# A change to a kernel

A Trainium2 kernel in Tile for eight cores. Each change is traced through the code before it is run; then its result is given, and at the end why.

## The inputs

From the reference program:

~~~python
kernel_name = 'mk_xattn_ffn_d1_seqx_r4_3fc444'
~~~

The reference program's inputs, by name, type and shape, before any split over the cores:

~~~text
x: bfloat16 [128, 128, 256]
ctx_1024: bfloat16 [128, 128, 256]
L0_xattn_Wq: bfloat16 [256, 256]
L0_xattn_Wk: bfloat16 [256, 256]
L0_xattn_Wv: bfloat16 [256, 256]
L0_xattn_lambda_q1: bfloat16 [8]
L0_xattn_lambda_q2: bfloat16 [8]
L0_xattn_lambda_k1: bfloat16 [8]
L0_xattn_lambda_k2: bfloat16 [8]
L0_ffn_gate_w: bfloat16 [16, 256]
L0_ffn_w_gate: bfloat16 [16, 256, 128]
L0_ffn_w_up: bfloat16 [16, 256, 128]
L0_ffn_w_down: bfloat16 [16, 128, 256]
L0_ffn_ws_gate: bfloat16 [256, 128]
L0_ffn_ws_up: bfloat16 [256, 128]
L0_ffn_ws_down: bfloat16 [128, 256]
~~~

## The kernel

This version passes the check below.

~~~python
from collections import deque
import concourse.bass as bass
import concourse.tile as tile
from concourse import mybir
from concourse.replica_groups import CoreAddress, get_dma_mask_from_physical, logical_to_physical_core_id
BF = mybir.dt.bfloat16
F16 = mybir.dt.float16
F32 = mybir.dt.float32
U32 = mybir.dt.uint32
I32 = mybir.dt.int32
ACT = mybir.ActivationFunctionType
ALU = mybir.AluOpType
AX = mybir.AxisListType
P = 128
NB = 16
D = 256
NE = 16
GROUPS = [[2 * g, 2 * g + 1] for g in range(8)]
R_LO = 1e-30
CHUNKS = [list(range(0, 7)), list(range(7, 16))]
def input_shard_spec():
    s = ("core_a", "core_b", "hbm")
    return {"x": (s, None, None), "ctx_1024": (s, None, None)}
def to_rank0(arm):
    phys = logical_to_physical_core_id(arm.logical - arm.logical % 8, arm.pa.node_id)
    a = CoreAddress.from_physical(phys)
    return a.pnc, a.rid, get_dma_mask_from_physical(arm.pa.phys, phys)
def kernel(tc, ins, outs):
    nc = tc.nc
    out = outs[0]
    x_in, ctx_in = ins["x"], ins["ctx_1024"]
    from contextlib import ExitStack
    with ExitStack() as es:
        ET = mybir.EngineType
        es.enter_context(tc.manual_schedule(engines={ET.PE, ET.Activation, ET.DVE, ET.Pool}))
        cp = es.enter_context(tc.tile_pool(name="const", bufs=1))
        pp = es.enter_context(tc.tile_pool(name="persist", bufs=1))
        wk = es.enter_context(tc.tile_pool(name="work", bufs=2))
        es_att = ExitStack()
        dp = es.enter_context(tc.tile_pool(name="dram", bufs=1, space=bass.MemoryType.DRAM))
        ps_sc = es.enter_context(tc.tile_pool(name="ps_sc", bufs=4, space=bass.MemoryType.PSUM))
        ps_av = es.enter_context(tc.tile_pool(name="ps_av", bufs=2, space=bass.MemoryType.PSUM))
        ps_ms = es.enter_context(tc.tile_pool(name="ps_ms", bufs=2, space=bass.MemoryType.PSUM))
        ap_ = es_att.enter_context(tc.tile_pool(name="attn", bufs=1))
        wa = es_att.enter_context(tc.tile_pool(name="wattn", bufs=2))
        def ms(name, dt=F32, parts=P):
            return ps_ms.tile([parts, 512 if dt == F32 else 1024], dt, tag="ms", name=name)
        x_sb = pp.tile([P, NB, D], BF, name="x_sb")
        ctx_sb = ap_.tile([P, NB, D], BF, name="ctx_sb")
        wnat = {nm: ap_.tile([P, 2, D], BF, name="nat" + nm) for nm in ("Wq", "Wk", "Wv")}
        def ldx(gi, qx_, qc_):
            lo, hi = GROUPS[gi][0], GROUPS[gi][-1] + 1
            qx_.dma_start(x_sb[:, lo:hi, :], x_in[lo:hi].rearrange("b t d -> t b d"))
            qc_.dma_start(ctx_sb[:, lo:hi, :], ctx_in[lo:hi].rearrange("b t d -> t b d"))
        def ldw(nm, q):
            q.dma_start(wnat[nm][:], ins["L0_xattn_" + nm][:, :].rearrange("(c p) i -> p c i", p=P))
        ldx(0, nc.sync, nc.scalar)
        ldw("Wq", nc.sync)
        ldw("Wk", nc.scalar)
        ldw("Wv", nc.sync)
        lv = ap_.tile([P, 4, 8], BF, name="lv")
        for i, nm in enumerate(("lambda_q1", "lambda_k1", "lambda_q2", "lambda_k2")):
            nc.scalar.dma_start(lv[:, i, :], ins["L0_xattn_" + nm].rearrange("(o n) -> o n", o=1).to_broadcast([P, 8]))
        ldx(1, nc.sync, nc.sync)
        ldx(2, nc.sync, nc.sync)
        gnat = ap_.tile([NE, D], BF, name="gnat")
        nc.sync.dma_start(gnat[:], ins["L0_ffn_gate_w"][:, :])
        wgu = [cp.tile([P, NE + 1, 2, P], BF, name=f"wgu{z}") for z in range(2)]
        wd = cp.tile([P, NE + 1, D], BF, name="wd")
        wd_warm = wnat["Wq"][:, 0, :]
        ones = cp.tile([P, P], BF, name="ones")
        nc.vector.memset(ones[:], 1.0)
        onesh = cp.tile([P, P], F16, name="onesh")
        nc.vector.memset(onesh[:], 1.0)
        ident = cp.tile([P, P], BF, name="ident")
        nc.gpsimd.affine_select(ident[:], ones[:], pattern=[[1, P]], compare_op=ALU.is_equal, fill=0.0, base=0, channel_multiplier=-1)
        identh = cp.tile([P, P], F16, name="identh")
        nc.gpsimd.affine_select(identh[:], onesh[:], pattern=[[1, P]], compare_op=ALU.is_equal, fill=0.0, base=0, channel_multiplier=-1)
        mh = cp.tile([P, 4], F32, name="mh")
        nc.vector.memset(mh[:], -0.5)
        Va = ap_.tile([P, 8, NE, 17], BF, name="Va")
        nc.vector.memset(Va[:, :, :, 16:17], 1.0)
        Qx = [pp.tile([P, 8, 2, 256], BF, name=f"Qx{i}") for i in range(3)]
        nc.vector.memset(Qx[0][:], 0.0)
        nc.gpsimd.memset(Qx[1][:], 0.0)
        nc.vector.memset(Qx[2][:], 0.0)
        su = cp.tile([P, P], BF, name="su")
        lti = cp.tile([NE, NE], BF, name="lti")
        io = cp.tile([P, NE], F32, name="io")
        iot = cp.tile([NE, 40], F32, name="iot")
        zt = cp.tile([P, D], F16, name="zt")
        jm = cp.tile([P, 8], F32, name="jm")
        WT = {}
        def wtrans(nm):
            wt = cp.tile([P, 2, D], BF, name="T" + nm)
            pt = ms("ptw", BF)
            for kk in range(2):
                for c in range(2):
                    nc.tensor.transpose(pt[:, kk * D + c * P:kk * D + (c + 1) * P], wnat[nm][:, c, kk * P:(kk + 1) * P], ident[:])
            if nm == "Wv":
                nc.vector.tensor_copy(wt[:].rearrange("p k d -> p (k d)"), pt[:, 0:512])
            else:
                nc.scalar.copy(
                    wt[:].rearrange("p k (g i j) -> p (k g) i j", i=8, j=8),
                    pt[:, 0:512].rearrange("p (g j i) -> p g i j", i=8, j=8))
            WT[nm] = wt
        def late_setup():
            nc.vector.memset(zt[:], 0.0)
            nc.gpsimd.affine_select(su[:], ones[:], pattern=[[1, P]], compare_op=ALU.is_gt, fill=0.0, base=0, channel_multiplier=-1)
            yield
            nc.gpsimd.affine_select(lti[:], ones[0:NE, 0:NE], pattern=[[1, NE]], compare_op=ALU.is_ge, fill=0.0, base=0, channel_multiplier=-1)
            nc.gpsimd.iota(io[:], pattern=[[1, NE]], base=0, channel_multiplier=0, allow_small_or_imprecise_dtypes=True)
            nc.gpsimd.iota(iot[:], pattern=[[P, 40]], base=0, channel_multiplier=0, allow_small_or_imprecise_dtypes=True)
            nc.vector.reduce_sum(jm[:], ident[:].rearrange("p (a j) -> p j a", j=8), axis=AX.X)
            yield
        def late_loads():
            hold = lambda ap: nc.gpsimd.memset(ap, 0.0)
            for gi in range(3, len(GROUPS)):
                b0 = GROUPS[gi][0]
                hold(x_sb[0:1, b0, 0:1])
                hold(ctx_sb[0:1, b0, 0:1])
                ldx(gi, nc.sync, nc.sync)
                yield from rest(3)
            for h in range(2):
                for z, nm in ((0, "w_gate"), (1, "w_up")):
                    yield from rest(3)
                    hold(wgu[z][0:1, 8 * h, 0, 0:1])
                    nc.sync.dma_start(wgu[z][:, 8 * h:8 * h + 8, :, :].rearrange("p e c m -> p e (c m)"), ins["L0_ffn_" + nm][8 * h:8 * h + 8].rearrange("e (p c) m -> p e (c m)", c=2))
                yield from rest(3)
                hold(wd[0:1, 8 * h, 0:1])
                nc.sync.dma_start(wd[:, 8 * h:8 * h + 8, :], ins["L0_ffn_w_down"][8 * h:8 * h + 8].rearrange("e m h -> m e h"))
            yield from rest(2)
            for t in (wgu[0][0:1, NE, 0, 0:1], wgu[1][0:1, NE, 0, 0:1], wd[0:1, NE, 0:1]):
                hold(t)
            nc.sync.dma_start(wgu[0][:, NE, :, :].rearrange("p c m -> p (c m)"), ins["L0_ffn_ws_gate"][:, :].rearrange("(p c) m -> p (c m)", c=2))
            nc.sync.dma_start(wgu[1][:, NE, :, :].rearrange("p c m -> p (c m)"), ins["L0_ffn_ws_up"][:, :].rearrange("(p c) m -> p (c m)", c=2))
            nc.sync.dma_start(wd[:, NE, :], ins["L0_ffn_ws_down"][:, :])
            for c2 in range(2):
                for q in range(0, TMs[c2], 8):
                    yield from rest(6)
                    n = min(8, TMs[c2] - q)
                    nc.gpsimd.dma_start(xsd[c2][P * q:P * (q + n), :].rearrange("(p s) d -> p s d", p=P), zt[:].unsqueeze(1).to_broadcast([P, n, D]))
        x1 = pp.tile([P, NB, D], F32, name="x1")
        xn2 = pp.tile([P, NB, D], F16, name="xn2")
        xn2T = pp.tile([P, 2, NB * P], F16, name="xn2T")
        ob = xn2[:].bitcast(BF)
        st1 = pp.tile([P, NB, 6], F32, name="st1")
        mv1 = pp.tile([P, NB, 2], F32, name="mv1")
        ve1 = pp.tile([P, NB], F32, name="ve1")
        nm1 = pp.tile([P, NB], F32, name="nm1")
        nm2 = pp.tile([P, NB], F32, name="nm2")
        rs1 = pp.tile([P, NB], F32, name="rs1")
        st2 = pp.tile([P, NB, 6], F32, name="st2")
        mv2 = pp.tile([P, NB, 2], F32, name="mv2")
        ve2 = pp.tile([P, NB], F32, name="ve2")
        rs2 = pp.tile([P, NB], F32, name="rs2")
        Rall = pp.tile([P, NB, 32], F32, name="Rall")
        lamn = cp.tile([P, 1], F32, name="lamn")
        gwT = cp.tile([P, 2, NE], BF, name="gwT")
        def small_setup():
            lp = ap_.tile([P, 2, 8], F32, name="lp")
            nc.vector.tensor_mul(lp[:, 0, :], lv[:, 0, :], lv[:, 1, :])
            nc.vector.tensor_mul(lp[:, 1, :], lv[:, 2, :], lv[:, 3, :])
            ls = ap_.tile([P, 2], F32, name="ls")
            nc.vector.reduce_sum(ls[:], lp[:], axis=AX.X)
            le = ap_.tile([P, 2], F32, name="le")
            nc.scalar.activation(le[:], ls[:], ACT.Exp)
            nc.vector.tensor_sub(lamn[:], le[:, 1:2], le[:, 0:1])
            nc.vector.tensor_scalar(lamn[:], lamn[:], -0.8, None, ALU.add)
            yield
            pt = ms("ptg", BF)
            for kk in range(2):
                nc.tensor.transpose(pt[:, kk * NE:(kk + 1) * NE], gnat[:].rearrange("p (d two) -> p two d", two=2)[:, kk, :], ident[0:NE, 0:NE])
            nc.vector.tensor_copy(gwT[:], pt[:, 0:2 * NE].rearrange("p (k e) -> p k e", k=2))
            yield
        G = {}
        live = [0]
        done = [-1]
        tail = [False]
        def acq(n=1):
            while live[0] + n > 2:
                yield
            live[0] += n
        def rel(n=1):
            live[0] -= n
        slots = {"t": 4, "c": 4, "g": 1, "sc": 4, "xn": 6, "av": 2}
        def take(k, n=1):
            while slots[k] < n:
                yield
            slots[k] -= n
        def drop():
            if not tail[0]:
                yield
                yield
            live[0] -= 1
            yield
        def rest(n):
            for _ in range(n):
                yield
        xnr = {}
        def ln(gi):
            grp = GROUPS[gi]
            n = len(grp)
            b0 = grp[0]
            gs = slice(b0, b0 + n)
            for b in grp:
                nc.vector.bn_stats(st1[:, b, :], x_sb[:, b, :])
                nc.vector.bn_aggr(mv1[:, b, :], st1[:, b, :])
                yield
            nc.vector.tensor_scalar(ve1[:, gs], mv1[:, gs, 1], 1e-5, None, ALU.add)
            if gi:
                yield from rest(2)
            nc.gpsimd.tensor_tensor(rs1[:, gs], ve1[:, gs], mh[:, 0:n], ALU.pow)
            yield from rest(3 if gi else 1)
            nc.vector.scalar_tensor_tensor(nm1[:, gs], mv1[:, gs, 0], -1.0, rs1[:, gs], ALU.mult, ALU.mult)
            yield from take("xn", 2)
            if gi:
                yield from rest(2)
            xns = []
            for b in grp:
                xn = wa.tile([P, D], F16, bufs=6, name="xn")
                (nc.vector if gi == 0 and b % 2 else nc.gpsimd).tensor_scalar(xn[:], x_sb[:, b, :], rs1[:, b:b + 1], nm1[:, b:b + 1], ALU.mult, ALU.add)
                xns.append(xn)
                yield
            if gi:
                yield from rest(4)
            xnr[gi] = xns
            yield
        def prep(gi):
            grp = GROUPS[gi]
            n = len(grp)
            b0 = grp[0]
            xT = wa.tile([P, 2, n * P], F16, tag="xT", name="xT")
            cT = wa.tile([P, 2, n * P], BF, tag="cT", name="cT")
            for h in range(0, n, 2):
                yield from acq()
                pt = ms("ptc", BF)
                for i in range(2):
                    for kk in range(2):
                        nc.tensor.transpose(pt[:, (kk * 2 + i) * P:(kk * 2 + i + 1) * P], ctx_sb[:, b0 + h + i, kk * P:(kk + 1) * P], ident[:])
                yield
                nc.vector.tensor_copy(cT[:, :, h * P:(h + 2) * P], pt[:, 0:512].rearrange("p (k t) -> p k t", k=2))
                yield from drop()
            while gi not in xnr:
                yield
            xns = xnr.pop(gi)
            for h in range(0, n, 2):
                yield from acq()
                pt = ms("ptx", F16)
                for i in range(2):
                    for kk in range(2):
                        nc.tensor.transpose(pt[:, (kk * 2 + i) * P:(kk * 2 + i + 1) * P], xns[h + i][:, kk * P:(kk + 1) * P], identh[:])
                yield
                nc.vector.tensor_copy(xT[:, :, h * P:(h + 2) * P], pt[:, 0:512].rearrange("p (k t) -> p k t", k=2))
                slots["xn"] += 2
                yield from drop()
            while done[0] < gi - 3:
                yield
            qx = Qx[gi % 3]
            QT = wa.tile([P, 2, n * P], BF, tag="QT", name="QT")
            KT = wa.tile([P, 2, n * P], BF, bufs=3, tag="KT", name="KT")
            for w, src, dst in ((WT["Wq"], xT, QT), (WT["Wk"], cT, KT)):
                yield from acq()
                pq = ms("pq").rearrange("p (c t) -> p c t", c=2)
                for c in range(2):
                    for kk in range(2):
                        nc.tensor.matmul(pq[:, c, 0:n * P], w[:, kk, c * P:(c + 1) * P], src[:, kk, :], start=(kk == 0), stop=(kk == 1))
                yield
                if gi == 0:
                    for c in range(2):
                        nc.vector.tensor_copy(dst[:, c, :], pq[:, c, 0:n * P])
                else:
                    nc.vector.tensor_copy(dst[:], pq[:, :, 0:n * P])
                yield from drop()
                if dst is QT:
                    for j in range(8):
                        (nc.scalar if gi == 0 and j % 2 else nc.sync).dma_start(qx[bass.ds(j, 16, step=8), j, :, :], QT[bass.ds(j, 16, step=8), :, :])
            for h in range(0, n, 2):
                yield from acq()
                pv = ms("pv")
                for i in range(2):
                    for kk in range(2):
                        nc.tensor.matmul(pv[:, i * D:(i + 1) * D], cT[:, kk, (h + i) * P:(h + i + 1) * P], WT["Wv"][:, kk, :], start=(kk == 0), stop=(kk == 1))
                yield
                for i in range(2):
                    nc.scalar.copy(Va[:, (b0 + h + i) % 8, :, 0:16], pv[:, i * D:(i + 1) * D].rearrange("p (h d) -> p h d", d=16))
                yield from drop()
            for bi, b in enumerate(grp):
                G[b] = (qx, KT, bi)
        cur = {}
        def scores(b, c, rr):
            qx, KT, bi = G[b]
            if c == 0 and rr == 0:
                cur[b] = (wa.tile([P, 32, P], BF, name="E"), wa.tile([P, 32, 16], F32, name="A"))
            E = cur[b][0]
            scs = []
            for r in range(2):
                sc = ps_sc.tile([P, 512], F32, tag="sc", name="sc")
                scs.append((r, sc))
                lo = 64 * r
                nc.tensor.matmul(
                    sc[:].rearrange("p (j t) -> p j t", j=4),
                    KT[lo:lo + 64, c, bi * P:(bi + 1) * P],
                    qx[lo:lo + 64, 4 * rr:4 * rr + 4, c, bi * P:(bi + 1) * P],
                    start=True, stop=True)
            for r, sc in scs:
                s0 = c * 16 + r * 8 + rr * 4
                nc.scalar.activation(E[:, s0:s0 + 4, :], sc[:].rearrange("p (j t) -> p j t", t=P), ACT.Exp, scale=0.35355339059327373)
        avt = {}
        def avs(b, c, rr):
            E, A = cur[b]
            va = Va[:, b % 8]
            if rr == 0:
                avt[b, c] = ps_av.tile([P, 512], F32, tag="av", name="av")
            av = avt[b, c][:, 0:272].rearrange("p (s d) -> p s d", d=17)
            for s in [*range(4 * rr, 4 * rr + 4), *range(8 + 4 * rr, 12 + 4 * rr)]:
                nc.tensor.matmul(av[:, s, :], E[:, c * 16 + s, :], va[:, c * 8 + s // 2, :], start=True, stop=True)
            nc.tensor.matmul(avt[b, c][:, 272:512], ident[:], wd_warm[:, 0:240], start=True, stop=True)
        def norm(b, c):
            A = cur[b][1]
            av = avt.pop((b, c))[:, 0:272].rearrange("p (s d) -> p s d", d=17)
            cs = slice(c * 16, c * 16 + 16)
            nc.vector.reciprocal(Rall[:, b, cs], av[:, :, 16])
            nc.vector.tensor_tensor(A[:, cs, :], av[:, :, 0:16], Rall[:, b, cs].unsqueeze(2).to_broadcast([P, 16, 16]), ALU.mult)
        posted = [-1]
        def post(b):
            A = cur.pop(b)[1]
            Av = A[:].rearrange("p (h two) d -> p h two d", two=2)
            yield
            t1 = wa.tile([P, 16, 16], F32, name="t1")
            nc.vector.scalar_tensor_tensor(t1[:], Av[:, :, 1, :], lamn[:, 0:1], Av[:, :, 0, :], ALU.mult, ALU.add)
            yield
            last = b >= NB - 2
            (nc.vector if last else nc.gpsimd).tensor_tensor(x1[:, b, :], t1[:].rearrange("p h d -> p (h d)"), x_sb[:, b, :], ALU.add)
            yield from rest(1 if last else 4)
            nc.vector.bn_stats(st2[:, b, :], x1[:, b, :])
            nc.vector.bn_aggr(mv2[:, b, :], st2[:, b, :])
            nc.vector.tensor_scalar(ve2[:, b:b + 1], mv2[:, b, 1:2], 1e-5, None, ALU.add)
            yield from rest(1 if last else 2)
            nc.gpsimd.tensor_tensor(rs2[:, b:b + 1], ve2[:, b:b + 1], mh[:, 0:1], ALU.pow)
            yield from rest(2 if last else 3)
            nc.vector.scalar_tensor_tensor(nm2[:, b:b + 1], mv2[:, b, 0:1], -1.0, rs2[:, b:b + 1], ALU.mult, ALU.mult)
            yield from rest(1)
            nc.gpsimd.tensor_scalar(xn2[:, b, :], x1[:, b, :], rs2[:, b:b + 1], nm2[:, b:b + 1], ALU.mult, ALU.add)
            yield from rest(2 if last else 4)
            yield from acq()
            pt = ms("pt2", F16)
            for kk in range(2):
                nc.tensor.transpose(pt[:, kk * P:(kk + 1) * P], xn2[:, b, :].rearrange("p (d two) -> p two d", two=2)[:, kk, :], identh[:])
            yield
            nc.vector.tensor_copy(xn2T[:, :, b * P:(b + 1) * P], pt[:, 0:256].rearrange("p (k t) -> p k t", k=2))
            posted[0] = b
            yield from drop()
        def slow_batch(i):
            one = lambda t: t[:, bass.ds(i, 1), :].rearrange("p a d -> p (a d)")
            sw = lambda shape, dt, name: wa.tile(shape, dt, bufs=1, name="slow_" + name)
            xn = sw([P, D], F16, "xn")
            nc.vector.tensor_scalar(xn[:], one(x_sb), rs1[:, bass.ds(i, 1)], nm1[:, bass.ds(i, 1)], ALU.mult, ALU.add)
            xTs, cTs = sw([P, 2, P], F16, "xT"), sw([P, 2, P], BF, "cT")
            for src, dst, dt, idn in ((xn[:], xTs, F16, identh), (one(ctx_sb), cTs, BF, ident)):
                pt = ms("slow_pt", dt)
                for kk in range(2):
                    nc.tensor.transpose(pt[:, kk * P:(kk + 1) * P], src[:, kk * P:(kk + 1) * P], idn[:])
                nc.vector.tensor_copy(dst[:].rearrange("p k t -> p (k t)"), pt[:, 0:256])
            QTs, KTs = sw([P, 2, P], BF, "QT"), sw([P, 2, P], BF, "KT")
            for w, src, dst in ((WT["Wq"], xTs, QTs), (WT["Wk"], cTs, KTs)):
                for c in range(2):
                    pq = ms("slow_pq")
                    for kk in range(2):
                        nc.tensor.matmul(pq[:, 0:P], w[:, kk, c * P:(c + 1) * P], src[:, kk, :], start=(kk == 0), stop=(kk == 1))
                    nc.vector.tensor_copy(dst[:, c, :], pq[:, 0:P])
            pv = ms("slow_pv")
            for kk in range(2):
                nc.tensor.matmul(pv[:, 0:D], cTs[:, kk, :], WT["Wv"][:, kk, :], start=(kk == 0), stop=(kk == 1))
            va = sw([P, NE, 17], BF, "va")
            nc.vector.memset(va[:], 1.0)
            nc.vector.tensor_copy(va[:, :, 0:16], pv[:, 0:D].rearrange("p (h d) -> p h d", d=16))
            A = wk.tile([P, 32, 16], F32, tag="sil", name="slow_A")
            for c in range(2):
                for r in range(4):
                    lo, s0, j0 = 64 * (r // 2), c * 16 + r * 4, 4 * (r % 2)
                    sc = ms("slow_sc")
                    qm = sw([P, 4, P], BF, "qm")
                    for j in range(4):
                        nc.vector.tensor_scalar(qm[:, j], QTs[:, c, :], jm[:, j0 + j:j0 + j + 1], None, ALU.mult)
                    for j in range(4):
                        nc.tensor.matmul(sc[:, j * P:(j + 1) * P], qm[lo:lo + 64, j, :], KTs[lo:lo + 64, c, :], start=True, stop=True)
                    scv = sc[:].rearrange("p (j k) -> p j k", j=4)
                    mx = sw([P, 4], F32, "mx")
                    nc.vector.reduce_max(mx[:], scv, axis=AX.X)
                    df = wk.tile([P, 4, P], F32, tag="sila", bufs=1, name="slow_df")
                    nc.vector.tensor_tensor(df[:], scv, mx[:].unsqueeze(2).to_broadcast([P, 4, P]), ALU.subtract)
                    e = sw([P, 4, P], BF, "e")
                    nc.scalar.activation(e[:], df[:], ACT.Exp, scale=0.35355339059327373)
                    pt = ms("slow_et", BF)
                    for j in range(4):
                        nc.tensor.transpose(pt[:, j * P:(j + 1) * P], e[:, j, :], ident[:])
                    eT = sw([P, 4, P], BF, "eT")
                    nc.vector.tensor_copy(eT[:].rearrange("p j t -> p (j t)"), pt[:, 0:512])
                    av = ms("slow_av")
                    for j in range(4):
                        nc.tensor.matmul(av[:, j * 17:(j + 1) * 17], eT[:, j, :], va[:, (s0 + j) // 2, :], start=True, stop=True)
                    avv = av[:, 0:68].rearrange("p (j d) -> p j d", d=17)
                    rc = sw([P, 4], F32, "rc")
                    nc.vector.reciprocal(rc[:], avv[:, :, 16])
                    nc.vector.tensor_tensor(A[:, s0:s0 + 4, :], avv[:, :, 0:16], rc[:].unsqueeze(2).to_broadcast([P, 4, 16]), ALU.mult)
            Av = A[:].rearrange("p (h two) d -> p h two d", two=2)
            t1 = sw([P, 16, 16], F32, "t1")
            nc.vector.scalar_tensor_tensor(t1[:], Av[:, :, 1, :], lamn[:, 0:1], Av[:, :, 0, :], ALU.mult, ALU.add)
            xr = t1[:].rearrange("p h d -> p (h d)")
            nc.vector.tensor_tensor(xr, xr, one(x_sb), ALU.add)
            nc.vector.tensor_copy(one(x1), xr)
            st, mv, sm = sw([P, 6], F32, "st"), sw([P, 2], F32, "mv"), sw([P, 3], F32, "sm")
            nc.vector.bn_stats(st[:], xr)
            nc.vector.bn_aggr(mv[:], st[:])
            nc.vector.tensor_scalar(sm[:, 0:1], mv[:, 1:2], 1e-5, None, ALU.add)
            nc.gpsimd.tensor_tensor(sm[:, 1:2], sm[:, 0:1], mh[:, 0:1], ALU.pow)
            nc.vector.scalar_tensor_tensor(sm[:, 2:3], mv[:, 0:1], -1.0, sm[:, 1:2], ALU.mult, ALU.mult)
            xn = sw([P, D], F16, "xn2")
            nc.vector.tensor_scalar(xn[:], xr, sm[:, 1:2], sm[:, 2:3], ALU.mult, ALU.add)
            nc.vector.tensor_copy(one(xn2), xn[:])
            pt = ms("slow_p2", F16)
            for kk in range(2):
                nc.tensor.transpose(pt[:, kk * P:(kk + 1) * P], xn[:].rearrange("p (d two) -> p two d", two=2)[:, kk, :], identh[:])
            nc.vector.tensor_copy(xn2T[:, :, bass.ds(i * P, P)], pt[:, 0:256].rearrange("p (k t) -> p k t", k=2))
        def guard(ci):
            bs = CHUNKS[ci]
            b0, nb = bs[0], len(bs)
            while posted[0] < bs[-1]:
                yield
            R = Rall[:, b0:b0 + nb, :].rearrange("p b s -> p (b s)")
            gd = pp.tile([P, 4], F32, name=f"gd{ci}")
            okb = pp.tile([P, 1], BF, name=f"okb{ci}")
            nc.vector.tensor_reduce(gd[:, 0:1], R, axis=AX.X, op=ALU.min)
            nc.vector.tensor_reduce(gd[:, 1:2], R, axis=AX.X, op=ALU.max)
            nc.vector.tensor_scalar(gd[:, 2:3], gd[:, 0:1], R_LO, None, ALU.is_ge)
            nc.vector.tensor_scalar(gd[:, 3:4], gd[:, 1:2], 1e30, None, ALU.is_le)
            nc.vector.tensor_tensor(okb[:], gd[:, 2:3], gd[:, 3:4], ALU.mult)
            yield from slack()
            yield from acq()
            pf = ms("pf")
            nc.tensor.matmul(pf[0:1, 0:1], okb[:], ones[:, 0:1], start=True, stop=True)
            yield
            fl = pp.tile([1, 1], I32, name=f"fl{ci}")
            nc.vector.tensor_scalar(fl[:], pf[0:1, 0:1], 127.5, None, ALU.is_lt)
            rel()
            yield from slack()
            yield from take("g")
            yield from acq(2)
            fv = nc.values_load(fl[0:1, 0:1], engines=[ET.PE, ET.Activation, ET.DVE, ET.Pool, ET.SP], min_val=0, max_val=1, skip_runtime_bounds_check_because="the result of a comparison is 0 or 1")
            with tc.If(fv > 0):
                with tc.For_i(b0, b0 + nb) as i:
                    slow_batch(i)
            rel(2)
            slots["g"] += 1
            guarded.append(ci)
            yield
        guarded = []
        tiled = []
        fin_b = set()
        def slack():
            yield
            if not finish[0]:
                yield
        finish = [False]
        def gate(ci):
            bs = CHUNKS[ci]
            nb = len(bs)
            L = pp.tile([P, nb, NE], F32, name=f"L{ci}")
            M8 = pp.tile([P, nb, 8], F32, name=f"M8{ci}")
            I8 = pp.tile([P, nb, 8], U32, name=f"I8{ci}")
            yield from guard(ci)
            yield from acq()
            pl = ms("pl")
            for i, b in enumerate(bs):
                for kk in range(2):
                    nc.tensor.matmul(pl[:, i * NE:(i + 1) * NE], xn2T[:, kk, b * P:(b + 1) * P], gwT[:, kk, :], start=(kk == 0), stop=(kk == 1))
            yield
            nc.vector.tensor_copy(L[:].rearrange("p b e -> p (b e)"), pl[:, 0:nb * NE])
            rel()
            for i in range(nb):
                nc.vector.max(M8[:, i, :], L[:, i, :])
                if i % 3 == 2:
                    yield
            for i in range(nb):
                nc.vector.max_index(I8[:, i, :], M8[:, i, :], L[:, i, :])
                if i % 3 == 2:
                    yield
            If = pp.tile([P, nb, 2], F32, name=f"If{ci}")
            nc.vector.tensor_copy(If[:], I8[:, :, 0:2])
            m1 = pp.tile([P, nb, NE], BF, name=f"m1{ci}")
            m2 = pp.tile([P, nb, NE], BF, name=f"m2{ci}")
            iob = io[:].unsqueeze(1).to_broadcast([P, nb, NE])
            for m, i in ((m1, 0), (m2, 1)):
                nc.vector.tensor_tensor(m[:], iob, If[:, :, i:i + 1].to_broadcast([P, nb, NE]), ALU.is_equal)
            G["m", ci] = (m1, m2)
            sg = pp.tile([P, nb, 2], F32, name=f"sg{ci}")
            G["w", ci] = sg
            G["M8", ci] = M8
            yield
        def weights(ci):
            sg, M8 = G["w", ci], G["M8", ci]
            nb = len(CHUNKS[ci])
            nc.vector.tensor_scalar(sg[:], M8[:, :, 0:2], -1.0, 80.0, ALU.mult, ALU.min)
            yield
            nc.scalar.activation(sg[:], sg[:], ACT.Exp)
            if ci == 1:
                tail[0] = True
            yield
            nc.vector.tensor_scalar(sg[:], sg[:], 1.0, None, ALU.add)
            nc.vector.reciprocal(sg[:], sg[:])
            sm = pp.tile([P, nb], F32, name=f"sm{ci}")
            nc.vector.tensor_tensor(sm[:], sg[:, :, 0], sg[:, :, 1], ALU.add)
            yield
            nc.vector.tensor_scalar(sm[:], sm[:], 1e-20, None, ALU.add)
            nc.vector.reciprocal(sm[:], sm[:])
            nc.vector.scalar_tensor_tensor(sg[:], sm[:].unsqueeze(2).to_broadcast([P, nb, 2]), 2.5, sg[:], ALU.mult, ALU.mult)
            weighted.append(ci)
            yield
        weighted = []
        def glu(mm, n, h):
            if tail[0]:
                yield from take("sc", 2)
                pg, pu = [ps_sc.tile([P, 512], F32, tag="sc", name=nm) for nm in ("pg", "pu")]
                mm(0, pg)
                mm(1, pu)
                yield
                s = wk.tile([P, 512], BF, tag="sil", name="sil")
                nc.scalar.activation(s[:, 0:n], pg[:, 0:n], ACT.Silu)
                yield
                nc.vector.tensor_tensor(h, s[:, 0:n], pu[:, 0:n], ALU.mult)
                slots["sc"] += 2
            else:
                yield from take("g")
                yield from acq()
                pg = ms("pg")
                mm(0, pg)
                yield
                s = wk.tile([P, 512], F32, tag="sil", name="th")
                nc.scalar.activation(s[:, 0:n], pg[:, 0:n], ACT.Tanh, scale=0.5)
                yield
                a = wk.tile([P, 512], F32, tag="sila", bufs=1, name="sila")
                nc.vector.scalar_tensor_tensor(a[:, 0:n], s[:, 0:n], 1.0, pg[:, 0:n], ALU.add, ALU.mult)
                rel()
                yield
                yield from acq()
                pu = ms("pu")
                mm(1, pu)
                yield
                nc.vector.scalar_tensor_tensor(h, a[:, 0:n], 0.5, pu[:, 0:n], ALU.mult, ALU.mult)
                rel()
                slots["g"] += 1
            yield
        def shared(ci, hsh):
            bs = CHUNKS[ci]
            for i in range(0, len(bs), 4):
                n = min(4, len(bs) - i) * P
                t0 = bs[i] * P
                def mm(z, pz):
                    for kk in range(2):
                        nc.tensor.matmul(pz[:, 0:n], wgu[z][:, NE, kk, :], xn2T[:, kk, t0:t0 + n], start=(kk == 0), stop=(kk == 1))
                yield from glu(mm, n, hsh[:, i * P:i * P + n])
        TMs = [2 * len(c) + 15 for c in CHUNKS[:2]]
        xsd, yd = [], []
        for ci in range(2):
            xsd.append(dp.tile([TMs[ci] * P, D], F16, name=f"xsd{ci}"))
            yd.append(dp.tile([TMs[ci] * P, D], BF, name=f"yd{ci}"))
        def par(gens, width):
            act = []
            gens = deque(gens)
            while gens or act:
                if gens and len(act) < width:
                    act.append(gens.popleft())
                for g in list(act):
                    if next(g, "end") == "end":
                        act.remove(g)
                yield
        evr = {}
        loaded = [False]
        def tiles(ci, t0, n, xs, et, yv):
            yield from take("t")
            yield from acq()
            pt = ms("pxs", F16)
            for i in range(n):
                for kk in range(2):
                    nc.tensor.transpose(pt[:, (kk * 2 + i) * P:(kk * 2 + i + 1) * P], xs[:, t0 % 8 + i, :].rearrange("p (d two) -> p two d", two=2)[:, kk, :], identh[:])
            yield
            xsT = wk.tile([P, 2, 2 * P], F16, bufs=4, name="xsT")
            nc.vector.tensor_copy(xsT[:, :, 0:n * P], pt[:, 0:512].rearrange("p (k t) -> p k t", k=2)[:, :, 0:n * P])
            rel()
            yield
            yield from take("sc")
            g = ps_sc.tile([P, 2, 2 * P], F32, tag="sc", name="pgu")
            q0 = t0 - t0 % 8
            if (ci, q0) not in evr:
                _, evr[ci, q0] = nc.values_load_multi_w_load_instructions(et[0:1, q0:min(q0 + 8, TMs[ci])], engines=[ET.PE], min_val=0, max_val=NE - 1, skip_runtime_bounds_check_because="clamped to 15 by the min above and a count of true comparisons is never negative")
            ev = evr[ci, q0][t0 - q0:t0 - q0 + n]
            for z in range(2):
                for i in range(n):
                    for kk in range(2):
                        nc.tensor.matmul(g[:, z, i * P:(i + 1) * P], wgu[z][:, bass.ds(ev[i], 1), kk, :].rearrange("p a m -> p (a m)"), xsT[:, kk, i * P:(i + 1) * P], start=(kk == 0), stop=(kk == 1))
            yield
            s = wk.tile([P, 512], BF, tag="sil", name="sil")
            nc.scalar.activation(s[:, 0:n * P], g[:, 0, 0:n * P], ACT.Silu)
            yield
            h = wk.tile([P, 2 * P], BF, bufs=4, name="h")
            nc.vector.tensor_tensor(h[:, 0:n * P], s[:, 0:n * P], g[:, 1, 0:n * P], ALU.mult)
            slots["sc"] += 1
            yield
            yield from take("av")
            py = ps_av.tile([P, 512], F32, tag="av", name="py")
            for q in range(n):
                nc.tensor.matmul(py[:, q * D:(q + 1) * D], h[:, q * P:(q + 1) * P], wd[:, bass.ds(ev[q], 1), :].rearrange("p a h -> p (a h)"), start=True, stop=True)
            yield
            Y = wk.tile([P, 2, D], BF, bufs=4, name="Y")
            nc.scalar.copy(Y[:, 0:n, :], py[:, 0:n * D].rearrange("p (s d) -> p s d", d=D))
            slots["av"] += 1
            nc.sync.dma_start(yv[:, t0:t0 + n, :], Y[:, 0:n, :])
            slots["t"] += 1
            yield
        def comb(ci, i, b, slu, hsh):
            sg = G["w", ci]
            while not loaded[0]:
                yield
            if ci == 0:
                yield from rest(2 * i)
            yield from take("c")
            Yg = wk.tile([P, 2, D], BF, bufs=4, name="Yg")
            dg = wk.tile([P, 2, P], BF, bufs=4, name="dg")
            for k in range(2):
                nc.gpsimd.indirect_dma_start(Yg[:, k, :], None, yd[ci][:], bass.IndirectOffsetOnAxis(slu[:, k, i:i + 1], 0))
                nc.vector.tensor_scalar(dg[:, k, :], ident[:], sg[:, i, k:k + 1], None, ALU.mult)
                yield
            yield from rest(8 if ci == 0 else 3)
            yield from acq()
            po = ms("po")
            nc.tensor.matmul(po[:, 0:D], hsh[:, i * P:(i + 1) * P], wd[:, NE, :], start=True, stop=False)
            for k in range(2):
                nc.tensor.matmul(po[:, 0:D], dg[:, k, :], Yg[:, k, :], start=False, stop=(k == 1))
            yield
            nc.vector.tensor_tensor(ob[:, b, :], po[:, 0:D], x1[:, b, :], ALU.add)
            fin_b.add(b)
            slots["c"] += 1
            rel()
            yield
        def sparse(ci):
            bs = CHUNKS[ci]
            nb = len(bs)
            T = 2 * nb + 15
            yield from gate(ci)
            bg.append(weights(ci))
            m1, m2 = G["m", ci]
            M = pp.tile([P, nb, NE], BF, name=f"M{ci}")
            nc.vector.tensor_tensor(M[:], m1[:], m2[:], ALU.add)
            yield from slack()
            yield from acq()
            pc = ms("pc", parts=NE)
            for i in range(nb):
                nc.tensor.matmul(pc[:, 0:P], M[:, i, :], ones[:], start=(i == 0), stop=(i == nb - 1))
            yield
            md = pp.tile([NE, P], I32, name=f"md{ci}")
            nc.vector.tensor_scalar(md[:], pc[:, 0:P], 127.0, None, ALU.add)
            rel()
            nc.vector.tensor_scalar(md[:], md[:], -128, None, ALU.bitwise_and)
            nt = pp.tile([NE, P], BF, name=f"nt{ci}")
            nc.vector.tensor_copy(nt[:], md[:])
            yield from slack()
            yield from acq()
            pr = ms("pr")
            nc.tensor.matmul(pr[:, 0:nb * NE], su[:], M[:].rearrange("p b e -> p (b e)"), start=True, stop=False)
            for i in range(nb - 1):
                nc.tensor.matmul(pr[:, (i + 1) * NE:nb * NE].rearrange("p (b e) -> p b e", e=NE), ones[:], M[:, i:i + 1, :].to_broadcast([P, nb - 1 - i, NE]), start=False, stop=False)
            nc.tensor.matmul(pr[:, 0:nb * NE].rearrange("p (b e) -> p b e", e=NE), nt[:], su[0:NE, 0:NE].unsqueeze(1).to_broadcast([NE, nb, NE]), start=False, stop=True)
            yield
            prv = pr[:, 0:nb * NE].rearrange("p (b e) -> p b e", e=NE)
            sl = pp.tile([P, 2, nb], F32, name=f"sl{ci}")
            tmps = []
            for k, m in enumerate((m1, m2)):
                tmp = wk.tile([P, 9, NE], F32, name="tmp")
                nc.vector.tensor_tensor(tmp[:, 0:nb, :], m[:], prv, ALU.mult)
                tmps.append(tmp)
            rel()
            yield
            yield from acq()
            pcum = ms("pcum", parts=NE)
            nc.tensor.matmul(pcum[:, 0:T], lti[:], nt[:, 0:T], start=True, stop=True)
            yield
            cm = pp.tile([NE, T], BF, name=f"cm{ci}")
            nc.vector.tensor_tensor(cm[:], pcum[:, 0:T], iot[:, 0:T], ALU.is_le)
            rel()
            for k in range(2):
                nc.vector.reduce_sum(sl[:, k, :], tmps[k][:, 0:nb, :], axis=AX.X)
            slu = pp.tile([P, 2, nb], U32, name=f"slu{ci}")
            nc.vector.tensor_copy(slu[:], sl[:])
            yield from slack()
            yield from acq()
            pe = ms("pe")
            nc.tensor.matmul(pe[0:1, 0:T], ones[0:NE, 0:1], cm[:], start=True, stop=True)
            yield
            et = pp.tile([1, T], I32, name=f"et{ci}")
            nc.vector.tensor_scalar(et[:], pe[0:1, 0:T], 15.0, None, ALU.min)
            rel()
            while ci not in weighted:
                yield
            hsh = pp.tile([P, nb * P], BF, name=f"hsh{ci}")
            def scat():
                sct = []
                for i, b in enumerate(bs):
                    for k in range(2):
                        ins_ = nc.gpsimd.indirect_dma_start(xsd[ci][:], bass.IndirectOffsetOnAxis(slu[:, k, i:i + 1], 0), xn2[:, b, :], None)
                        for o in sct:
                            tc.declare_no_dep(getattr(ins_, "ins", ins_), getattr(o, "ins", o), reason="every scatter of a chunk writes slots of its own")
                        sct.append(ins_)
                        yield
                        if not tail[0]:
                            yield
                yield from rest(3 if tail[0] else 6)
            def rest_of():
                yield from shared(ci, hsh)
            yield from par([scat(), rest_of()], 2)
            xv = xsd[ci][0:T * P, :].rearrange("(s p) d -> p s d", p=P)
            xss = []
            for lo in range(0, T, 8):
                hi = min(T, lo + 8)
                if ci == 1 and lo < 16:
                    xs = x_sb[:, lo:lo + 8, :].bitcast(F16)
                else:
                    xs = wk.tile([P, 8, D], F16, bufs=4, tag="xs", name="xs")
                nc.gpsimd.dma_start(xs[:, 0:hi - lo, :], xv[:, lo:hi, :])
                xss.append(xs)
            loaded[0] = ci == 1
            yield from rest(3 if tail[0] else 6)
            while not tail[0]:
                yield
            if ci == 1:
                while 0 not in tiled:
                    yield
            yv = yd[ci][0:T * P, :].rearrange("(s p) d -> p s d", p=P)
            yield from par([tiles(ci, t0, min(2, T - t0), xss[t0 // 8], et, yv) for t0 in range(0, T, 2)], 4)
            tiled.append(ci)
            yield from rest(3 if tail[0] else 6)
            yield from par([comb(ci, i, b, slu, hsh) for i, b in enumerate(bs)], 4 if ci else nb)
        def run(g):
            for _ in g:
                pass
        posts, bg = [], []
        pgens = [prep(gi) for gi in range(1, len(GROUPS))]
        lgens = [ln(gi) for gi in range(1, len(GROUPS))]
        def rnd():
            for g in list(posts):
                if next(g, "end") == "end":
                    posts.remove(g)
            for gs in (lgens, pgens):
                for g in gs[:2]:
                    if next(g, "end") == "end":
                        gs.remove(g)
            for g in list(bg):
                if next(g, "end") == "end":
                    bg.remove(g)
        cur_g = [0]
        rn = [0]
        def dummy(n, src=None):
            for i in range(n):
                nc.tensor.matmul(warm[:, 0:P], ones[:], ones[:], start=True, stop=True)
        warm = ps_av.tile([P, 512], F32, tag="av", name="warm")
        dummy(28)
        l0 = ln(0)
        for _ in range(3):
            next(l0)
        for nm in ("Wq", "Wk", "Wv"):
            wtrans(nm)
        p0 = prep(0)
        for _ in range(3):
            next(p0)
        for _ in l0:
            pass
        for _ in p0:
            dummy(5)
        for _ in range(4):
            next(lgens[0])
        dummy(24)
        prev = prev2 = None
        bg += [late_setup(), small_setup(), late_loads()]
        for gi, grp in enumerate(GROUPS):
            cur_g[0] = gi
            while grp[-1] not in G:
                rnd()
            for b in grp:
                for c in range(2):
                    for rr in range(2):
                        scores(b, c, rr)
                        rnd()
                        if prev is not None:
                            avs(prev[0], prev[1], rr)
                        if rr == 0 and prev2 is not None:
                            norm(*prev2)
                            if prev2[1] == 1:
                                posts.append(post(prev2[0]))
                        rnd()
                    prev, prev2 = (b, c), prev
                for ci, ch in enumerate(CHUNKS[:2]):
                    if b == ch[-1]:
                        bg.append(sparse(ci))
            done[0] = gi
        finish[0] = True
        norm(*prev2)
        for rr in range(2):
            avs(prev[0], prev[1], rr)
        norm(*prev)
        posts.append(post(prev[0]))
        while 1 not in guarded:
            rnd()
        es_att.close()
        fin = es.enter_context(tc.tile_pool(name="fin", bufs=1))
        pid0 = nc.partition_id(engines=[ET.Activation, ET.SP])
        ov = out[:, :, :].rearrange("(r b) t d -> t r b d", r=8)
        pieces = [[(0, 2)], [(2, 2)], [(4, 3)], [(7, 3)], [(10, 2)], [(12, 2)], [(14, 2)]]
        evs = {b0: fin.tile([P, 8, nb, D], BF, name=f"ev{b0}")[:] for b0, nb in ((0, 2), (2, 2), (4, 3), (7, 3), (10, 2))}
        for b0, q in ((12, Qx[0]), (14, Qx[2])):
            evs[b0] = q[:].rearrange("p j c t -> p (j c t)").rearrange("p (r b d) -> p r b d", r=8, b=2)
        def send(k, cc):
            for arm in tc.SwitchCoreId([ET.Pool]):
                pid, rid, mask = to_rank0(arm)
                r = arm.logical % 8
                for b0, nb in pieces[k]:
                    cc.remote_dma(evs[b0][:, r].rearrange("p b d -> p (b d)"), ob[:, b0:b0 + nb, :].rearrange("p b d -> p (b d)"), remote_sem=cc.sems[k], pid=pid, routing_id=rid, dma_engine_mask=mask)
        def recv(k, cc):
            yield from rest(6 if k < 3 else 3)
            for arm in tc.SwitchCoreId([ET.Pool]):
                if arm.logical % 8 == 0:
                    cc.wait_inc(cc.sems[k], len(pieces[k]) * (4 * 16 + 4 * 8), acquire=[evs[b0] for b0, _ in pieces[k]])
            yield from rest(2)
            todo = [(b0, i) for b0, nb in pieces[k] for i in range(nb)]
            while todo:
                now, todo = todo[:1 if k < 3 else 3], todo[1 if k < 3 else 3:]
                with tc.If(pid0 < 1):
                    for b0, i in now:
                        nc.scalar.dma_start(ov[:, :, b0 + i, :], evs[b0][:, :, i, :])
                if todo:
                    yield from rest(2 if k < 3 else 1)
        with tc.collective(replica_groups=[list(range(8))], shared_outs=[*evs.values()], sems=len(pieces)) as cc:
            k = 0
            while posts or bg or k < len(pieces):
                rnd()
                while k < len(pieces) and all(b in fin_b for b0, nb in pieces[k] for b in range(b0, b0 + nb)):
                    send(k, cc)
                    bg.append(recv(k, cc))
                    k += 1
~~~

## The check

Each version is built for the chip and then run in the instruction-level simulator with its race detector on. The run must end, and the outputs must be finite and agree with the reference within bounds. A version can fail by a data race, a semaphore race, a deadlock, NaN or inf, wrong values, a read of memory that it has not written, or a refusal by the build. The simulator fills memory that was never written with NaN and refuses most reads of bytes that still belong to an earlier tile. Tile gives a tile its slot at its first write; tiles of one tag take their slots in the order in which the code first writes them, while other ready work may be reordered; a deadlock over slots is found when the kernel is built. The race detector takes semaphore waits and drains, with what follows from them, as order. Queue order serves between TensorE's matmuls and transposes, except in the row-tile case below; on another engine it does not order a compute instruction's write after an earlier compute instruction's read, whatever the distance. It also counts as data races, when nothing orders them, two engines on one PSUM bank and 32-partition quadrant, reads included; two matmuls from different row tiles of one tiling mode into one bank and quadrant; and two Pool instructions in which different Q7 cores both read or both write the same 16 partitions, the cores being counted from each operand's start partition. A wait on an engine's compute instruction covers its earlier compute instructions. Most reads of SBUF or PSUM bytes last written under another tensor's name are refused, padding included.

## Change 1, to the kernel above

~~~diff
--- before.py
+++ after.py
@@ -17,7 +17,7 @@
 NE = 16
 GROUPS = [[2 * g, 2 * g + 1] for g in range(8)]
 R_LO = 1e-30
-CHUNKS = [list(range(0, 7)), list(range(7, 16))]
+CHUNKS = [list(range(0, 8)), list(range(8, 16))]
 def input_shard_spec():
     s = ("core_a", "core_b", "hbm")
     return {"x": (s, None, None), "ctx_1024": (s, None, None)}
@@ -43,7 +43,10 @@
         ps_ms = es.enter_context(tc.tile_pool(name="ps_ms", bufs=2, space=bass.MemoryType.PSUM))
         ap_ = es_att.enter_context(tc.tile_pool(name="attn", bufs=1))
         wa = es_att.enter_context(tc.tile_pool(name="wattn", bufs=2))
+        early = [True]
         def ms(name, dt=F32, parts=P):
+            if early[0]:
+                return ps_sc.tile([parts, 512 if dt == F32 else 1024], dt, tag="sc", name=name)
             return ps_ms.tile([parts, 512 if dt == F32 else 1024], dt, tag="ms", name=name)
         x_sb = pp.tile([P, NB, D], BF, name="x_sb")
         ctx_sb = ap_.tile([P, NB, D], BF, name="ctx_sb")
@@ -63,6 +66,7 @@
             nc.scalar.dma_start(lv[:, i, :], ins["L0_xattn_" + nm].rearrange("(o n) -> o n", o=1).to_broadcast([P, 8]))
         ldx(1, nc.sync, nc.sync)
         ldx(2, nc.sync, nc.sync)
+        ldx(3, nc.sync, nc.sync)
         gnat = ap_.tile([NE, D], BF, name="gnat")
         nc.sync.dma_start(gnat[:], ins["L0_ffn_gate_w"][:, :])
         wgu = [cp.tile([P, NE + 1, 2, P], BF, name=f"wgu{z}") for z in range(2)]
@@ -83,7 +87,6 @@
         Qx = [pp.tile([P, 8, 2, 256], BF, name=f"Qx{i}") for i in range(3)]
         nc.vector.memset(Qx[0][:], 0.0)
         nc.gpsimd.memset(Qx[1][:], 0.0)
-        nc.vector.memset(Qx[2][:], 0.0)
         su = cp.tile([P, P], BF, name="su")
         lti = cp.tile([NE, NE], BF, name="lti")
         io = cp.tile([P, NE], F32, name="io")
@@ -115,7 +118,7 @@
             yield
         def late_loads():
             hold = lambda ap: nc.gpsimd.memset(ap, 0.0)
-            for gi in range(3, len(GROUPS)):
+            for gi in range(4, len(GROUPS)):
                 b0 = GROUPS[gi][0]
                 hold(x_sb[0:1, b0, 0:1])
                 hold(ctx_sb[0:1, b0, 0:1])
@@ -158,20 +161,12 @@
         lamn = cp.tile([P, 1], F32, name="lamn")
         gwT = cp.tile([P, 2, NE], BF, name="gwT")
         def small_setup():
-            lp = ap_.tile([P, 2, 8], F32, name="lp")
-            nc.vector.tensor_mul(lp[:, 0, :], lv[:, 0, :], lv[:, 1, :])
-            nc.vector.tensor_mul(lp[:, 1, :], lv[:, 2, :], lv[:, 3, :])
-            ls = ap_.tile([P, 2], F32, name="ls")
-            nc.vector.reduce_sum(ls[:], lp[:], axis=AX.X)
-            le = ap_.tile([P, 2], F32, name="le")
-            nc.scalar.activation(le[:], ls[:], ACT.Exp)
-            nc.vector.tensor_sub(lamn[:], le[:, 1:2], le[:, 0:1])
-            nc.vector.tensor_scalar(lamn[:], lamn[:], -0.8, None, ALU.add)
-            yield
+            yield from acq()
             pt = ms("ptg", BF)
             for kk in range(2):
                 nc.tensor.transpose(pt[:, kk * NE:(kk + 1) * NE], gnat[:].rearrange("p (d two) -> p two d", two=2)[:, kk, :], ident[0:NE, 0:NE])
             nc.vector.tensor_copy(gwT[:], pt[:, 0:2 * NE].rearrange("p (k e) -> p k e", k=2))
+            rel()
             yield
         G = {}
         live = [0]
@@ -769,16 +764,31 @@
             next(l0)
         for nm in ("Wq", "Wk", "Wv"):
             wtrans(nm)
+        lp = ap_.tile([P, 2, 8], F32, name="lp")
+        nc.vector.tensor_mul(lp[:, 0, :], lv[:, 0, :], lv[:, 1, :])
+        nc.vector.tensor_mul(lp[:, 1, :], lv[:, 2, :], lv[:, 3, :])
+        ls = ap_.tile([P, 2], F32, name="ls")
+        nc.vector.reduce_sum(ls[:], lp[:], axis=AX.X)
+        le = ap_.tile([P, 2], F32, name="le")
+        nc.scalar.activation(le[:], ls[:], ACT.Exp)
         p0 = prep(0)
         for _ in range(3):
             next(p0)
         for _ in l0:
             pass
-        for _ in p0:
-            dummy(5)
-        for _ in range(4):
-            next(lgens[0])
-        dummy(24)
+        l1, p1 = lgens.pop(0), pgens.pop(0)
+        for i, _ in enumerate(p0):
+            dummy(2)
+            if i > 2:
+                next(l1, None)
+        nc.vector.tensor_sub(lamn[:], le[:, 1:2], le[:, 0:1])
+        nc.vector.tensor_scalar(lamn[:], lamn[:], -0.8, None, ALU.add)
+        for _ in l1:
+            pass
+        nc.gpsimd.memset(Qx[2][:], 0.0)
+        for _ in p1:
+            dummy(2)
+        early[0] = False
         prev = prev2 = None
         bg += [late_setup(), small_setup(), late_loads()]
         for gi, grp in enumerate(GROUPS):
@@ -814,9 +824,9 @@
         fin = es.enter_context(tc.tile_pool(name="fin", bufs=1))
         pid0 = nc.partition_id(engines=[ET.Activation, ET.SP])
         ov = out[:, :, :].rearrange("(r b) t d -> t r b d", r=8)
-        pieces = [[(0, 2)], [(2, 2)], [(4, 3)], [(7, 3)], [(10, 2)], [(12, 2)], [(14, 2)]]
-        evs = {b0: fin.tile([P, 8, nb, D], BF, name=f"ev{b0}")[:] for b0, nb in ((0, 2), (2, 2), (4, 3), (7, 3), (10, 2))}
-        for b0, q in ((12, Qx[0]), (14, Qx[2])):
+        pieces = [[(0, 3)], [(3, 3)], [(6, 2)], [(8, 3)], [(11, 2)], [(13, 2)], [(15, 1)]]
+        evs = {b0: fin.tile([P, 8, nb, D], BF, name=f"ev{b0}")[:] for b0, nb in ((0, 3), (3, 3), (8, 3), (11, 2), (15, 1))}
+        for b0, q in ((6, Qx[0]), (13, Qx[2])):
             evs[b0] = q[:].rearrange("p j c t -> p (j c t)").rearrange("p (r b d) -> p r b d", r=8, b=2)
         def send(k, cc):
             for arm in tc.SwitchCoreId([ET.Pool]):
~~~

### Trace

1. The diff, in order.
- `CHUNKS` becomes 8+8, touching every `nb`/`T` shape, `xsd`, `yd`, `hsh` and `xss`.
- `ms` takes tag "sc" of `ps_sc` (4 banks) while `early[0]`.
- `ldx(3)` moves into the prologue; `late_loads` starts at group 4.
- The `Qx[2]` memset moves from DVE to Pool, later.
- The lambda arithmetic leaves `small_setup`, which gains `acq`/`rel`.
- The prologue runs `ln(1)` and `prep(1)` whole, with fewer dummies.
- `pieces`/`evs` are recut; `Qx[0]` now holds piece b0=6, `Qx[2]` b0=13.

2. Chunk shapes. `TMs` = 2*8+15 = 31 twice, formerly 29 and 33. 1024 tokens times two choices fill 16 full tiles; rounding 16 experts adds at most 15, so 31 is enough. `iot` has 40 columns, `tmp` has 9 batches, and `pl`/`pr` use 128 of 512 columns. Zeroing takes q=0,8,16,24 with n=8,8,8,7, covering 31 tiles. `tiles` runs t0=0..30, the last with n=1; `et[0:1, 24:31]` gives 7 values and index 30-24=6 exists. `shared` runs i=0 and 4, each n=512, within one bank. Chunk totals over `pp` are 16 batches and 62 tiles as before.

3. The `xs` slots. Chunk 0 takes lo=0,8,16,24: four tiles for four bufs. Chunk 1 takes lo=0,8 from `x_sb` and lo=16,24 from `wk`: two tiles, formerly three. Do these wait for ever? They need the readers of chunk 0's first two tiles, which are PE transposes. The `tiles(0)` path uses PE, DVE, ACT and SP and no Pool instruction, so a Pool queue held on these loads does not block the readers. Fewer slots are needed than before. Closed.

4. `loaded[0] = ci == 1`. If chunk 0 reached this line after chunk 1, `comb` would spin for ever. Each batch makes 8 `rnd()` calls. Step (7,1) is index 15; its norm comes at index 17, near round 69. `post(7)` yields 1+1+4+2+3+1+4+1 = 17, so `posted` is 7 near round 86. Guard, gate and routing add about 23, scatter 32+6: about round 147 without contention. The loop ends at 128; `post(15)` takes about 10, then guard, gate, routing, 16 scatter rounds and 3 of rest put chunk 1 beyond 170. The remaining preps end near group 7, so contention on chunk 0 is bounded, and `tail[0]` shortens its scatter. The margin is about 30 rounds; it closes, as an estimate.

5. `ms` on tag "sc". Each tile is one 2 KiB bank (512 F32 or 1024 two-byte). The prologue writes three `ptw` tiles, each transposed and copied at once, then five per prep. `live` never exceeds 1 in the prologue, so a fifth tile's first write follows the first tile's copy in code. No slot cycle. `early[0] = False` comes after `for _ in p1`, so no early tile has uses left to emit. Could a score matmul with 64 rows collide with an earlier 128-row matmul in its bank? The slot is freed by the DVE or ACT copy, which waited for the earlier matmul, and the new tile waits for that copy. Within `scores` the two row tiles still use separate `sc` tiles, hence separate banks. Closed.

6. Accumulation in these banks. `pv` does start/stop for i=0 and then start for i=1. The PSUM page of the Trainium skill says a first matmul clears bits over the bank, not data; group 0 is already complete, so its sums stand. `pq` behaves alike.

7. Loads. The round order is lgens, pgens, bg. After the prologue `lgens[:2]` is `ln(2)`, `ln(3)`, and `prep(3)` transposes `ctx_sb` 6 and 7 in the first rounds. Who writes them? The new `ldx(3, nc.sync, nc.sync)` before. `ldx(4)` is emitted in round 1, then groups 5, 6, 7 at rounds 4, 7, 10. `ln(4)` starts only when `ln(2)` ends, after 16 yields. Each load precedes its readers. `prep(4)` starts after `prep(2)`. Closed.

8. Prologue generators. `l0` reaches its third yield; `p0` stops inside `drop` with live=1. `l0` then finishes and sets `xnr[0]`. `prep(0)` has 20 yields, 17 left, so `l1` is stepped for i=3..16, 14 times; it has 16 yields and `for _ in l1` finishes it. The "xn" count goes 6→4 for group 0, back to 6 at i=2, then 4 for group 1. `p1` needs `done[0] >= -2`; done is -1. `prep(1)` writes `Qx[1]`, whose memset is early, and `Va` 2 and 3. In the main loop `prep(3)` waits for done≥0 before its `KT` (fourth tile on three bufs) and before `Qx[0]`. `prep(4)` overwrites `Va` 0 and 1 after done≥1, when every `avs` of batches 0 and 1 is emitted. Closed.

9. `nc.gpsimd.memset(Qx[2][:], 0.0)` is emitted before any `rnd`, so before `prep(2)` emits its DMAs into `qx`; the write-after-write is tracked. Pool writes SBUF, which is legal, and full-height operands keep each Q7 core on its own partitions.

10. Lambda. `lv` is DMAed on the scalar queue before; DVE makes `ls`, ACT `le`, and after `p0` DVE makes `lamn`. ACT waits for `ls`, which needs only the earlier DMAs, so there is no cycle. First reads are in `post`, later. `small_setup` calls `acq`, defined by then. Can it starve? `drop` lowers `live` and yields, and bg runs later in the same round, so a slot is seen free. `gwT` is therefore emitted well before `gate`.

11. Slow path. `guard(0)` runs with `early` false, so `slow_batch` draws from the two "ms" banks, both cleared by `acq(2)`. `jm` and all of `x_sb`/`ctx_sb` are emitted by round 10. It closes.

12. Pieces: 3+3+2+3+2+2+1 = 16, contiguous. Keys 0,3,8,11,15 are in `fin`, 6 and 13 in `Qx`; both `Qx` pieces have nb=2 and 8*2*256 = 4096 elements, the size of a `Qx`. `fin` holds 3+3+3+2+1 = 12 batches at 4 KiB, 48 KiB, as before. Pieces 0-2 lie in chunk 0 and 3-6 in chunk 1, so the ordered sending can proceed.

13. Is `Qx[0]` free earlier, now for piece 2? Its last local use is group 6, its last readers the score matmuls before the loop ended; it is listed in `shared_outs` of a collective entered after that. The builder's handshake is not printed. `wait_inc` still expects 96 for one entry per piece; each transfer still spans 128 partitions, and the one-batch piece has 512 contiguous bytes per row. The engine count comes from `dma_engine_mask=mask`, which the diff leaves alone, so it does not change. `recv` with one batch takes `todo[:3]`, one item. Closed on the printed lines.

14. Weighing. No fault was reached. The riskiest new access is the use of score banks by `ms`, closed by `early[0] = False` after `p1` and by each copy preceding slot reuse; next is `loaded[0]`, with its margin of rounds. The forecast is that the version passes.

Verdict before the run: it passes the check (chance of passing: 84 in 100).

### Result

The version passed the check.

## Why change 1 passed

A near version read memory that it had not written, or went out of bounds:

~~~text
concourse.bass_interp.WorkerFailure: Worker process crashed during simulation: 1 (exit code 1), 2 (exit code 1), 3 (exit code 1), 4 (exit code 1), 5 (exit code 1), 6 (exit code 1), 7 (exit code 1), 8 (exit code 1)
Worker 1 raised RuntimeError: Attempt to read data for sbuf tensor x_sb_122 (id: 6) accessed memory that's uninitialized
(The other workers' errors are in this exception's `raised`, and on stderr.)
~~~

From that version to this one:

~~~diff
--- before.py
+++ after.py
@@ -67,4 +67,5 @@
         ldx(1, nc.sync, nc.sync)
         ldx(2, nc.sync, nc.sync)
+        ldx(3, nc.sync, nc.sync)
         gnat = ap_.tile([NE, D], BF, name="gnat")
         nc.sync.dma_start(gnat[:], ins["L0_ffn_gate_w"][:, :])
@@ -118,5 +119,5 @@
         def late_loads():
             hold = lambda ap: nc.gpsimd.memset(ap, 0.0)
-            for gi in range(3, len(GROUPS)):
+            for gi in range(4, len(GROUPS)):
                 b0 = GROUPS[gi][0]
                 hold(x_sb[0:1, b0, 0:1])
~~~

The place where it could most easily have broken is the moved group 3 load. The prologue now runs `ln(1)` and `prep(1)` to their ends, so in the first main-loop round `lgens[:2]` is `ln(2)` and `ln(3)`. `rnd` steps lgens and pgens before bg. In that round `ln(3)` emits `bn_stats` on `x_sb[:, 6, :]`, and `late_loads` comes later.

The near version issued group 3 from `late_loads`, after that read in code. Tile takes dependencies in the order of the code, so the read had no write to wait for. Its message names `x_sb` as uninitialized; the instruction is not named, but `ln(3)` on batch 6 is the only read of group 3 in `x_sb` that the code emits before the round 1 load. `ctx_sb` 6 and 7, read by `prep(3)` in the same round, were exposed too (not run separately).

`ldx(3, nc.sync, nc.sync)` in the prologue puts both writes first, and the loop then starts at 4. Group 4 is loaded in round 1, while `ln(4)` waits for `ln(2)`, 16 yields or more. In the earlier passing kernel `ln(1)` was unfinished at the loop, so `ln(3)` came well after round 1.

The rule is from the check: memory never written holds NaN and most reads of it are refused.

The trace in hindsight. Step 7 decided it: it took the round order lgens, pgens, bg, put `ln(3)` and `prep(3)` in the first rounds, and closed on the new `ldx(3, nc.sync, nc.sync)`. Step 14 ranked the score banks and `loaded[0]` above that load, though the near version broke at the load.

Recounted and holding: 16 yields in `ln(1)`, 20 in `prep(0)`, 14 steps of `l1`, loads at rounds 1, 4, 7, 10.

Step 4 rested on an estimate of rounds; the pass settles that the build met no endless spin there. Step 13 rested on the collective's handshake, which is not printed; the simulator accepts the reuse of `Qx[0]`, and the pass settles nothing about the chip.

To carry over. When a prologue consumes more stages of generators that are stepped round by round, list which stage each generator starts with in the first round and check that every load it reads is emitted earlier in code, counting the order of the lists within a round.
